# A change to a kernel

A Trainium2 kernel in Tile for eight cores. Each change is traced through the code before it is run; then its result is given, and at the end why.

## The inputs

From the reference program:

~~~python
kernel_name = 'mk_macaron_d1_jaxref_r4_59a067'
~~~

The reference program's inputs, by name, type and shape, before any split over the cores:

~~~text
L0_attn_x: bfloat16 [4, 2048, 256]
L0_attn_Wq: bfloat16 [256, 256]
L0_attn_Wk: bfloat16 [256, 256]
L0_attn_Wv: bfloat16 [256, 256]
L0_attn_Wproj: bfloat16 [256, 256]
L0_attn_lq1: bfloat16 [16]
L0_attn_lk1: bfloat16 [16]
L0_attn_lq2: bfloat16 [16]
L0_attn_lk2: bfloat16 [16]
L0_ffn_w_gate: bfloat16 [704, 256]
L0_ffn_w_up: bfloat16 [704, 256]
L0_ffn_w_down: bfloat16 [256, 704]
~~~

## The kernel

This version passes the check below.

~~~python
import math
import numpy as np
import concourse.bass as bass
import concourse.tile as tile
from concourse import mybir
F32 = mybir.dt.float32
BF = mybir.dt.bfloat16
I32 = mybir.dt.int32
I16 = mybir.dt.int16
ACT = mybir.ActivationFunctionType
OP = mybir.AluOpType
AX = mybir.AxisListType
LAMBDA_INIT = 0.8 - 0.6 * math.exp(-0.3 * 4)
RMS_EPS = float(np.finfo(np.float32).eps)
LN_EPS = 1e-5
GROUPS = [list(range(8))]
def input_shard_spec():
    return {
        "L0_attn_x": (("core_a", "core_b"), None, None),
        "L0_attn_Wq": ("hbm", None),
        "L0_attn_Wk": ("hbm", None),
        "L0_attn_Wv": ("hbm", None),
        "L0_ffn_w_down": (("core_a", "core_b", "hbm"), None),
    }
def kernel(tc, ins, outs):
    nc = tc.nc
    V, S, G, PE = nc.vector, nc.scalar, nc.gpsimd, nc.tensor
    x_in = ins["L0_attn_x"]
    out = outs[0]
    cst = tc.sbuf_pool(name="cst", bufs=1)
    wk = tc.sbuf_pool(name="wk", bufs=2)
    pp = tc.sbuf_pool(name="pp", bufs=6)
    ps_st = tc.psum_pool(name="ps_st", bufs=2)
    ps_pv = tc.psum_pool(name="ps_pv", bufs=2)
    ps_mm = tc.psum_pool(name="ps_mm", bufs=2)
    evp = tc.sbuf_pool(name="evp", bufs=2)
    with cst as cst, evp as evp, wk as wk, pp as pp, ps_st as ps_st, ps_pv as ps_pv, ps_mm as ps_mm:
        sp_pid = nc.sync.partition_id()
        pe_pid = nc.tensor.partition_id()
        sp_half = sp_pid % 2
        pe_half = pe_pid % 2
        pe_b = pe_pid // 2
        ident = cst.tile([128, 128], BF, name="ident")
        G.memset(ident[:], 0.0)
        G.affine_select(out=ident[:], in_=ident[:], compare_op=OP.not_equal, fill=1.0, base=0,
                        pattern=[[-1, 128]], channel_multiplier=1)
        cmask = cst.tile([128, 128], BF, name="cmask")
        G.memset(cmask[:], 1.0)
        G.affine_select(out=cmask[:], in_=cmask[:], compare_op=OP.is_ge, fill=0.0, base=0,
                        pattern=[[1, 128]], channel_multiplier=-1)
        inv = 1.0 / 10000.0 ** (np.arange(0, 16, 2, dtype=np.float32) / 16)
        fr = np.outer(np.arange(2048, dtype=np.float32), inv)
        c8, s8 = np.cos(fr), np.sin(fr)
        tab = np.concatenate([c8, c8, s8, -s8], axis=1).astype(np.float32)
        tab = tab.reshape(16, 128, 32).transpose(1, 0, 2).reshape(128, 16 * 32)
        sm = np.zeros((128, 2), np.float32)
        sm[(np.arange(128) // 16) % 2 == 0, 0] = 1.0
        sm[(np.arange(128) // 16) % 2 == 1, 1] = 1.0
        tab_d = nc.inline_tensor(np.ascontiguousarray(tab), name="rope_tab")
        sm_d = nc.inline_tensor(sm, name="slot_mask")
        rtab = cst.tile([128, 16, 32], BF, name="rtab")
        smask = cst.tile([128, 2], F32, name="smask")
        xo = []
        for c in range(4):
            t = cst.tile([128, 2, 256], BF, name=f"xo{c}")
            xo.append(t)
        wz = cst.tile([128, 704], BF, name="wz")
        V.memset(wz[:], 0.0)
        wg = ins["L0_ffn_w_gate"].rearrange("(b j) c -> b j c", j=16)
        wu = ins["L0_ffn_w_up"].rearrange("(b j) c -> b j c", j=16)
        for jj in range(2):
            nc.sync.dma_start(out=wz[jj * 44:(jj + 1) * 44, 0:256].unsqueeze(1), in_=wg[:, bass.ds(sp_pid * 2 + jj, 1), :])
            nc.sync.dma_start(out=wz[jj * 44:(jj + 1) * 44, 256:512].unsqueeze(1), in_=wu[:, bass.ds(sp_pid * 2 + jj, 1), :])
        nc.sync.dma_start(out=wz[96:128, :], in_=ins["L0_ffn_w_down"][:, :])
        for c in range(4):
            nc.sync.dma_start(
                out=xo[c][:],
                in_=x_in[0, bass.ds(sp_half * 256 + 512 * c, 256), :].rearrange("(t p) f -> p t f", p=128))
        wqkv = cst.tile([128, 3, 256], BF, name="wqkv")
        for i, n in enumerate(("L0_attn_Wq", "L0_attn_Wk")):
            src = ins[n][:, :].rearrange("(s g d) c -> s g d c", s=2, g=4)
            for s in range(2):
                for g in range(4):
                    p0 = 32 * g + 16 * s
                    S.dma_start(out=wqkv[p0:p0 + 16, i, :], in_=src[s, g])
        S.dma_start(out=wqkv[:, 2, :], in_=ins["L0_attn_Wv"][:, :])
        wpr = cst.tile([128, 2, 256], BF, name="wpr")
        S.dma_start(out=wpr[:], in_=ins["L0_attn_Wproj"][:, :].rearrange("(o p) c -> p o c", p=128))
        lqk = cst.tile([128, 4, 16], BF, name="lqk")
        for i, n in enumerate(("L0_attn_lq1", "L0_attn_lk1", "L0_attn_lq2", "L0_attn_lk2")):
            S.dma_start(out=lqk[:, i, :], in_=ins[n][:].unsqueeze(0).to_broadcast([128, 16]))
        G.dma_start(out=rtab[:].rearrange("p a b -> p (a b)"), in_=tab_d[:, :])
        G.dma_start(out=smask[:], in_=sm_d[:, :])
        def rsqrt(x, shape, tag, post=None):
            y = wk.tile(shape, F32, name=f"nr_y{tag}")
            a = wk.tile(shape, F32, name=f"nr_a{tag}")
            yi = y[:].bitcast(I32)
            V.tensor_scalar(yi, x.bitcast(I32), 1, None, op0=OP.logical_shift_right)
            V.tensor_scalar(yi, yi, -1.0, float(0x5F3759DF), op0=OP.mult, op1=OP.add)
            for it in range(2):
                V.tensor_tensor(a[:], y[:], y[:], op=OP.mult)
                V.scalar_tensor_tensor(a[:], a[:], -0.5, x, op0=OP.mult, op1=OP.mult)
                V.scalar_tensor_tensor(y[:], a[:], 1.5, y[:], op0=OP.add, op1=OP.mult)
            if post is not None:
                V.tensor_scalar(y[:], y[:], post, None, op0=OP.mult)
            return y
        def layernorm_stats(srcs, tag):
            T = len(srcs)
            st = wk.tile([128, T, 6], F32, name=f"ln_st{tag}")
            mv = wk.tile([128, T, 2], F32, name=f"ln_mv{tag}")
            ve = wk.tile([128, T], F32, name=f"ln_ve{tag}")
            for t in range(T):
                V.bn_stats(st[:, t, :], srcs[t])
                V.bn_aggr(mv[:, t, :], st[:, t, :])
            V.tensor_scalar(ve[:], mv[:, :, 1], LN_EPS, None, op0=OP.add)
            return mv, rsqrt(ve[:], [128, T], tag)
        def quant(h, T, nb, tag, floor):
            sh = [128, T, 16, nb]
            ab = wk.tile(sh, BF, name=f"q_ab{tag}")
            V.tensor_scalar(ab[:].bitcast(I16), h.bitcast(I16), 0x7FFF, None, op0=OP.bitwise_and)
            for w in (8, 4, 2, 1):
                V.tensor_tensor(ab[:, :, 0:w, :], ab[:, :, 0:w, :], ab[:, :, w:2 * w, :], op=OP.max)
            sc = wk.tile([128, T, nb], F32, name=f"q_sc{tag}")
            rs = wk.tile([128, T, nb], F32, name=f"q_rs{tag}")
            scb = wk.tile([128, T, 1, nb], BF, name=f"q_scb{tag}")
            rsb = wk.tile([128, T, 1, nb], BF, name=f"q_rsb{tag}")
            V.tensor_scalar(sc[:], ab[:, :, 0, :], 1.0 / 6.0, floor, op0=OP.mult, op1=OP.max)
            V.reciprocal(rs[:], sc[:])
            V.tensor_copy(scb[:, :, 0, :], sc[:])
            V.tensor_copy(rsb[:, :, 0, :], rs[:])
            e = wk.tile(sh, BF, name=f"q_e{tag}")
            V.tensor_tensor(h, h, rsb[:].to_broadcast(sh), op=OP.mult)
            V.tensor_scalar(e[:].bitcast(I16), h.bitcast(I16), 0x7F80, None, op0=OP.bitwise_and)
            V.tensor_scalar(e[:], e[:], 1.0, 96.0, op0=OP.max, op1=OP.mult)
            V.tensor_tensor(h, h, e[:], op=OP.add)
            V.tensor_tensor(h, h, e[:], op=OP.subtract)
            V.tensor_tensor(h, h, scb[:].to_broadcast(sh), op=OP.mult)
        wv3 = wz[:].rearrange("p (b j) -> p b j", j=16)
        wam = cst.tile([128, 44], F32, name="wam")
        wsc = cst.tile([128, 44], F32, name="wsc")
        wrs = cst.tile([128, 44], F32, name="wrs")
        wxn = cst.tile([128, 44, 16], F32, name="wxn")
        wm = cst.tile([128, 44, 16], F32, name="wm")
        V.tensor_reduce(wam[:], wv3, axis=AX.X, op=OP.max, apply_absolute_value=True)
        V.tensor_scalar(wsc[:], wam[:], 1.0 / 6.0, 1e-12, op0=OP.mult, op1=OP.max)
        V.reciprocal(wrs[:], wsc[:])
        V.tensor_scalar(wrs[:], wrs[:], 1.0 - 2.0 ** -22, None, op0=OP.mult)
        V.tensor_tensor(wxn[:], wv3, wrs[:].unsqueeze(2).to_broadcast([128, 44, 16]), op=OP.mult)
        V.tensor_scalar(wm[:].bitcast(I32), wxn[:].bitcast(I32), 0x7F800000, None, op0=OP.bitwise_and)
        V.tensor_scalar(wm[:], wm[:], 1.0, 1.5 * 2 ** 22, op0=OP.max, op1=OP.mult)
        V.tensor_tensor(wxn[:], wxn[:], wm[:], op=OP.add)
        V.tensor_tensor(wxn[:], wxn[:], wm[:], op=OP.subtract)
        wgu = cst.tile([128, 2, 16, 16], BF, name="wgu")
        wdn = cst.tile([128, 16, 44], BF, name="wdn")
        for gu in range(2):
            V.tensor_tensor(wgu[:, gu].rearrange("p j b -> p b j"), wxn[:, gu * 16:(gu + 1) * 16, :],
                            wsc[:, gu * 16:(gu + 1) * 16].unsqueeze(2).to_broadcast([128, 16, 16]), op=OP.mult)
        V.tensor_tensor(wdn[96:128].rearrange("p j b -> p b j"), wxn[96:128],
                        wsc[96:128].unsqueeze(2).to_broadcast([32, 44, 16]), op=OP.mult)
        wloc = cst.tile([128, 544], BF, name="wloc")
        wall = cst.tile([128, 8, 544], BF, name="wall")
        G.memset(wloc[:], 0.0)
        pt = ps_mm.tile([128, 2, 2, 88], BF, name="mm")
        for kt in range(2):
            for gu in range(2):
                PE.transpose(pt[:, kt, gu, :], wgu[0:88, gu, 8 * kt:8 * kt + 8, :].rearrange("p j b -> p (j b)"), ident[0:88, 0:88])
        S.copy(wloc[:, 0:352], pt[:].rearrange("p a b c -> p (a b c)"))
        pt = ps_mm.tile([128, 6, 32], BF, name="mm")
        wdf = wdn[96:128].rearrange("p j b -> p (j b)")
        for kt in range(6):
            n = 128 if kt < 5 else 64
            PE.transpose(pt[0:n, kt, :], wdf[:, kt * 128:kt * 128 + n], ident[96:128, 96:128])
        S.copy(wloc[:, 352:512], pt[:, 0:5, :].rearrange("p a b -> p (a b)"))
        S.copy(wloc[0:64, 512:544], pt[0:64, 5, :])
        def bcast(dst, src):
            with tc.collective(replica_groups=GROUPS, shared_outs=[dst[:]], sems=1) as cc:
                inc = cc.remote_dma_broadcast_einops(dst[:], src[:], remote_sem=cc.sems[0], repeat="R p f -> S p R f")
                cc.wait_inc(cc.sems[0], inc, acquire=[dst[:]])
        bcast(wall, wloc)
        wT = cst.tile([128, 2, 384], BF, name="wT")
        wpT = cst.tile([128, 2, 256], BF, name="wpT")
        def attn_weights():
            for ct in range(2):
                pt = ps_mm.tile([128, 3, 128], BF, name="mm")
                for i in range(3):
                    PE.transpose(pt[:, i, :], wqkv[:, i, ct * 128:(ct + 1) * 128], ident[:])
                S.copy(wT[:, ct, 0:256], pt[:, 0:2, :].rearrange("p a b -> p (a b)"))
                vs = wk.tile([128, 4], F32, name="vs")
                vf = wk.tile([128, 4, 32], F32, name="vf")
                V.tensor_copy(vf[:], pt[:, 2, :].rearrange("p (h e) -> p h e", e=32))
                V.tensor_reduce(vs[:], vf[:], axis=AX.X, op=OP.add)
                V.tensor_scalar(vs[:], vs[:], 1.0 / 32.0, None, op0=OP.mult)
                V.tensor_tensor(wT[:, ct, 256:384].rearrange("p (h e) -> p h e", e=32), vf[:],
                                vs[:].unsqueeze(2).to_broadcast([128, 4, 32]), op=OP.subtract)
            for ct in range(2):
                pt = ps_mm.tile([128, 2, 128], BF, name="mm")
                for o in range(2):
                    PE.transpose(pt[:, o, :], wpr[:, o, ct * 128:(ct + 1) * 128], ident[:])
                S.copy(wpT[:, ct, :], pt[:].rearrange("p a b -> p (a b)"))
        lam = cst.tile([128, 1], F32, name="lam")
        def lam_calc():
            lp = cst.tile([128, 2, 16], F32, name="lp")
            ls = cst.tile([128, 2], F32, name="ls")
            lv = lqk[:].rearrange("p (a b) d -> p a b d", b=2)
            V.tensor_tensor(lp[:], lv[:, :, 0, :], lv[:, :, 1, :], op=OP.mult)
            V.tensor_reduce(ls[:], lp[:], axis=AX.X, op=OP.add)
            S.activation(ls[:], ls[:], ACT.Exp)
            V.tensor_tensor(lam[:], ls[:, 0:1], ls[:, 1:2], op=OP.subtract)
            V.tensor_scalar(lam[:], lam[:], LAMBDA_INIT, None, op0=OP.add)
        def ffn(srcs, emit_out, tag):
            mv, rstd = layernorm_stats(srcs, "f")
            xq = wk.tile([128, 2, 16, 16], BF, name="xq")
            for t in range(2):
                V.tensor_scalar(xq[:, t], srcs[t].rearrange("p (b j) -> p j b", j=16),
                                mv[:, t, 0:1], rstd[:, t:t + 1], op0=OP.subtract, op1=OP.mult)
            quant(xq[:], 2, 16, "x", 1e-12)
            xqT = wk.tile([128, 2, 256], BF, name="xqT")
            pt = ps_mm.tile([128, 2, 256], BF, name="mm")
            xf = xq[:].rearrange("p t j b -> p t (j b)")
            for t in range(2):
                for kt in range(2):
                    PE.transpose(pt[:, kt, t * 128:(t + 1) * 128], xf[:, t, kt * 128:(kt + 1) * 128], ident[:])
            V.tensor_copy(xqT[:], pt[:])
            for t in range(2):
                h = wk.tile([128, 16, 44], BF, name="h")
                hf = h[:].rearrange("p j b -> p (j b)")
                for pc in range(2):
                    pg = ps_mm.tile([128, 352], F32, name="mm")
                    pu = ps_mm.tile([128, 352], F32, name="mm")
                    for gu, pt in ((0, pg), (1, pu)):
                        for kt in range(2):
                            o = kt * 176 + gu * 88
                            PE.matmul(pt[:], xqT[:, kt, t * 128:(t + 1) * 128], wall[:, 4 * pc:4 * pc + 4, o:o + 88],
                                      start=(kt == 0), stop=(kt == 1))
                    th = wk.tile([128, 352], BF, name="th")
                    S.activation(th[:], pg[:], ACT.Tanh, scale=0.5)
                    V.scalar_tensor_tensor(th[:], th[:], 1.0, pg[:], op0=OP.add, op1=OP.mult)
                    V.tensor_tensor(hf[:, pc * 352:(pc + 1) * 352], th[:], pu[:], op=OP.mult)
                quant(h[:].unsqueeze(1), 1, 44, "h", 2e-12)
                pt = ps_mm.tile([128, 6, 128], BF, name="mm")
                hT = wk.tile([128, 6, 128], BF, name="hT")
                for kt in range(6):
                    n = 128 if kt < 5 else 64
                    PE.transpose(pt[0:n, kt, :], hf[:, kt * 128:kt * 128 + n], ident[:])
                V.tensor_copy(hT[:, 0:5, :], pt[:, 0:5, :])
                V.tensor_copy(hT[0:64, 5, :], pt[0:64, 5, :])
                py = ps_mm.tile([128, 256], F32, name="mm")
                for kt in range(6):
                    n = 128 if kt < 5 else 64
                    PE.matmul(py[:], hT[0:n, kt, :], wall[0:n, :, 352 + kt * 32:352 + kt * 32 + 32],
                              start=(kt == 0), stop=(kt == 5))
                emit_out(t, py)
        x1 = [cst.tile([128, 2, 256], F32, name=f"x1_{c}") for c in range(4)]
        ev1 = {}
        ev2 = {}
        ev3 = {}
        def ffn1(c):
            def emit(t, py):
                V.scalar_tensor_tensor(x1[c][:, t, :], py[:], 0.25, xo[c][:, t, :], op0=OP.mult, op1=OP.add)
            ffn([xo[c][:, t, :] for t in range(2)], emit, "1")
            mv, rstd = layernorm_stats([x1[c][:, t, :] for t in range(2)], "a")
            xn = wk.tile([128, 2, 256], BF, name="xn")
            mine = wk.tile([128, 512], BF, name="mine1")
            pt = ps_mm.tile([128, 2, 256], BF, name="mm")
            for t in range(2):
                V.tensor_scalar(xn[:, t, :], x1[c][:, t, :], mv[:, t, 0:1], rstd[:, t:t + 1], op0=OP.subtract, op1=OP.mult)
                for ct in range(2):
                    PE.transpose(pt[:, ct, t * 128:(t + 1) * 128], xn[:, t, ct * 128:(ct + 1) * 128], ident[:])
            V.tensor_copy(mine[:], pt[:].rearrange("p a b -> p (a b)"))
            ev1[c] = evp.tile([128, 8, 512], BF, name="ev1")
            bcast(ev1[c], mine)
        qT = [cst.tile([128, 512], BF, name=f"qT{c}") for c in range(4)]
        kT = [[cst.tile([128, 512], BF, name=f"kT{c}_{s}") for s in range(2)] for c in range(4)]
        va = [cst.tile([128, 4, 4, 33], BF, name=f"va{c}") for c in range(4)]
        def qkv(c):
            G.memset(va[c][:, :, :, 32:33], 1.0)
            qk = wk.tile([128, 4, 16, 16], BF, name="qk")
            for rt in range(4):
                pq = ps_mm.tile([128, 384], F32, name="mm")
                for ct in range(2):
                    o = ct * 256 + (rt % 2) * 128
                    PE.matmul(pq[:], ev1[c][:, bass.ds(pe_b * 2 + rt // 2, 1), o:o + 128].rearrange("p a b -> p (a b)"),
                              wT[:, ct, :], start=(ct == 0), stop=(ct == 1))
                V.tensor_copy(qk[:, rt].rearrange("p m d -> p (m d)"), pq[:, 0:256])
                V.tensor_copy(va[c][:, rt, :, 0:32], pq[:, 256:384].rearrange("p (h e) -> p h e", e=32))
            sq = wk.tile([128, 4, 16, 16], BF, name="sq")
            ss = wk.tile([128, 64], F32, name="ss")
            V.tensor_tensor(sq[:], qk[:], qk[:], op=OP.mult)
            V.tensor_reduce(ss[:].rearrange("p (a b) -> p a b", b=16), sq[:], axis=AX.X, op=OP.add)
            V.tensor_scalar(ss[:], ss[:], 1.0 / 16.0, RMS_EPS, op0=OP.mult, op1=OP.add)
            r = rsqrt(ss[:], [128, 64], "qk")
            fl = "p t m d -> p (t m) d"
            qn = wk.tile([128, 4, 16, 16], BF, name="qn")
            t2 = wk.tile([128, 4, 16, 16], BF, name="t2")
            V.tensor_tensor(qn[:].rearrange(fl), qk[:].rearrange(fl), r[:].unsqueeze(2).to_broadcast([128, 64, 16]), op=OP.mult)
            tb = rtab[:, 4 * c:4 * c + 4, :].unsqueeze(2)
            G.tensor_tensor(t2[:, :, :, 0:8], qn[:, :, :, 8:16], tb[:, :, :, 16:24].to_broadcast([128, 4, 16, 8]), op=OP.mult)
            G.tensor_tensor(t2[:, :, :, 8:16], qn[:, :, :, 0:8], tb[:, :, :, 24:32].to_broadcast([128, 4, 16, 8]), op=OP.mult)
            G.tensor_tensor(qk[:], qn[:], tb[:, :, :, 0:16].to_broadcast([128, 4, 16, 16]), op=OP.mult)
            G.tensor_tensor(qk[:], qk[:], t2[:], op=OP.add)
            for i in range(2):
                pt = ps_mm.tile([128, 512], BF, name="mm")
                for rt in range(4):
                    PE.transpose(pt[:, rt * 128:(rt + 1) * 128], qk[:, rt, i * 8:(i + 1) * 8, :].rearrange("p m d -> p (m d)"), ident[:])
                if i == 0:
                    V.tensor_copy(qT[c][:], pt[:])
                else:
                    for s in range(2):
                        V.tensor_scalar(kT[c][s][:], pt[:], smask[:, s:s + 1], None, op0=OP.mult)
        def attn(c):
            oc = wk.tile([128, 4, 4, 32], F32, name="oc")
            dd = wk.tile([128, 4, 4], F32, name="dd")
            for h in range(4):
                s = h // 2
                pv = ps_pv.tile([128, 4, 2, 33], F32, name="pv")
                groups = [[(kb, 0, 512, 0)] for kb in range(4 * c)]
                groups += [[(4 * c, 0, 512, 0)], [(4 * c + 1, 0, 384, 128), (4 * c + 3, 384, 128, 384)], [(4 * c + 2, 0, 256, 256)]]
                n_pv = sum(2 * (w // 128) for g in groups for (_, _, w, _) in g)
                done = 0
                for gr in groups:
                    st = ps_st.tile([128, 2, 512], F32, name="st")
                    W = sum(w for (_, _, w, _) in gr)
                    for (kb, co, w, q0) in gr:
                        for i in range(2):
                            g = 32 * (2 * (h % 2) + i)
                            PE.matmul(st[:, i, co:co + w], kT[kb // 4][s][g:g + 32, (kb % 4) * 128:(kb % 4 + 1) * 128],
                                      qT[c][g:g + 32, q0:q0 + w], start=True, stop=True)
                    p = pp.tile([128, 2, 512], BF, name="p")
                    S.activation(p[:, :, 0:W], st[:, :, 0:W], ACT.Exp, scale=0.25)
                    for (kb, co, w, q0) in gr:
                        if kb >= 4 * c:
                            G.tensor_tensor(p[:, :, co:co + 128], p[:, :, co:co + 128],
                                            cmask[:].unsqueeze(1).to_broadcast([128, 2, 128]), op=OP.mult)
                    for (kb, co, w, q0) in gr:
                        for i in range(2):
                            for tt in range(w // 128):
                                t = q0 // 128 + tt
                                PE.matmul(pv[:, t, i, :], p[:, i, co + tt * 128:co + (tt + 1) * 128], va[kb // 4][:, kb % 4, h, :],
                                          start=(done == 0), stop=(done == n_pv - 1))
                                done += 1
                ov = wk.tile([128, 4, 2, 33], F32, name="ov")
                V.tensor_copy(ov[:], pv[:])
                dl = wk.tile([128, 4, 1], F32, name="dl")
                tb_ = wk.tile([128, 4, 32], F32, name="tb")
                V.tensor_scalar(dl[:], ov[:, :, 0, 32:33], lam[:, 0:1], None, op0=OP.mult)
                V.tensor_tensor(dd[:, :, h:h + 1], ov[:, :, 0, 32:33], ov[:, :, 1, 32:33], op=OP.mult)
                V.tensor_tensor(oc[:, :, h, :], ov[:, :, 0, 0:32], ov[:, :, 1, 32:33].to_broadcast([128, 4, 32]), op=OP.mult)
                V.tensor_tensor(tb_[:], ov[:, :, 1, 0:32], dl[:].to_broadcast([128, 4, 32]), op=OP.mult)
                V.tensor_tensor(oc[:, :, h, :], oc[:, :, h, :], tb_[:], op=OP.subtract)
            osq = wk.tile([128, 16, 32], F32, name="osq")
            ovr = wk.tile([128, 16], F32, name="ovr")
            ocf = oc[:].rearrange("p t h e -> p (t h) e")
            ddf = dd[:].rearrange("p t h -> p (t h)")
            V.tensor_tensor(osq[:], ocf, ocf, op=OP.mult)
            V.tensor_reduce(ovr[:], osq[:], axis=AX.X, op=OP.add)
            V.tensor_tensor(ddf, ddf, ddf, op=OP.mult)
            V.tensor_scalar(ddf, ddf, 32.0 * LN_EPS, None, op0=OP.mult)
            V.tensor_tensor(ovr[:], ovr[:], ddf, op=OP.add)
            r = rsqrt(ovr[:], [128, 16], "o", post=math.sqrt(32.0) * (1.0 - LAMBDA_INIT))
            on = wk.tile([128, 16, 32], BF, name="on")
            V.tensor_tensor(on[:], ocf, r[:].unsqueeze(2).to_broadcast([128, 16, 32]), op=OP.mult)
            mine = wk.tile([128, 512], BF, name="mine2")
            pt = ps_mm.tile([128, 512], BF, name="mm")
            for t in range(4):
                PE.transpose(pt[:, t * 128:(t + 1) * 128], on[:, 4 * t:4 * t + 4, :].rearrange("p h e -> p (h e)"), ident[:])
            V.tensor_copy(mine[:], pt[:])
            ev2[c] = evp.tile([128, 8, 512], BF, name="ev2")
            bcast(ev2[c], mine)
        def ffn2(c):
            x2 = wk.tile([128, 2, 256], F32, name="x2")
            for t in range(2):
                py = ps_mm.tile([128, 256], F32, name="mm")
                for hh in range(2):
                    PE.matmul(py[:], ev2[c][:, bass.ds(pe_b * 2 + hh, 1), bass.ds(pe_half * 256 + t * 128, 128)].rearrange("p a b -> p (a b)"),
                              wpT[:, hh, :], start=(hh == 0), stop=(hh == 1))
                V.tensor_tensor(x2[:, t, :], x1[c][:, t, :], py[:], op=OP.add)
            fo = wk.tile([128, 512], BF, name="fo")
            def emit(t, py):
                V.scalar_tensor_tensor(fo[:, t * 256:(t + 1) * 256], py[:], 0.25, x2[:, t, :], op0=OP.mult, op1=OP.add)
            ffn([x2[:, t, :] for t in range(2)], emit, "2")
            ev3[c] = evp.tile([128, 8, 512], BF, name="ev3")
            bcast(ev3[c], fo)
            ov = out[:, :, :].rearrange("b (c h t p) f -> c b h p t f", c=4, h=2, t=2)
            for b in range(4):
                for h in range(2):
                    nc.sync.dma_start(out=ov[c, b, h], in_=ev3[c][:, 2 * b + h, :].rearrange("p (t f) -> p t f", t=2))
        ffn1(0)
        attn_weights()
        lam_calc()
        qkv(0)
        ffn1(1)
        qkv(1)
        attn(0)
        ffn1(2)
        qkv(2)
        attn(1)
        ffn2(0)
        ffn1(3)
        qkv(3)
        attn(2)
        ffn2(1)
        attn(3)
        ffn2(2)
        ffn2(3)
~~~

## The check

Each version is built for the chip and then run in the instruction-level simulator with its race detector on. The run must end, and the outputs must be finite and agree with the reference within bounds. A version can fail by a data race, a semaphore race, a deadlock, NaN or inf, wrong values, a read of memory that it has not written, or a refusal by the build. The simulator fills memory that was never written with NaN and refuses most reads of bytes that still belong to an earlier tile. Tile gives a tile its slot at its first write; tiles of one tag take their slots in the order in which the code first writes them, while other ready work may be reordered; a deadlock over slots is found when the kernel is built.

## Change 1, to the kernel above

~~~diff
--- before.py
+++ after.py
@@ -7,6 +7,7 @@
 BF = mybir.dt.bfloat16
 I32 = mybir.dt.int32
 I16 = mybir.dt.int16
+F16 = mybir.dt.float16
 ACT = mybir.ActivationFunctionType
 OP = mybir.AluOpType
 AX = mybir.AxisListType
@@ -31,8 +32,8 @@
     wk = tc.sbuf_pool(name="wk", bufs=2)
     pp = tc.sbuf_pool(name="pp", bufs=6)
     ps_st = tc.psum_pool(name="ps_st", bufs=2)
-    ps_pv = tc.psum_pool(name="ps_pv", bufs=2)
-    ps_mm = tc.psum_pool(name="ps_mm", bufs=2)
+    ps_pv = tc.psum_pool(name="ps_pv", bufs=1)
+    ps_mm = tc.psum_pool(name="ps_mm", bufs=3)
     evp = tc.sbuf_pool(name="evp", bufs=2)
     with cst as cst, evp as evp, wk as wk, pp as pp, ps_st as ps_st, ps_pv as ps_pv, ps_mm as ps_mm:
         sp_pid = nc.sync.partition_id()
@@ -44,22 +45,19 @@
         G.memset(ident[:], 0.0)
         G.affine_select(out=ident[:], in_=ident[:], compare_op=OP.not_equal, fill=1.0, base=0,
                         pattern=[[-1, 128]], channel_multiplier=1)
-        cmask = cst.tile([128, 128], BF, name="cmask")
-        G.memset(cmask[:], 1.0)
-        G.affine_select(out=cmask[:], in_=cmask[:], compare_op=OP.is_ge, fill=0.0, base=0,
-                        pattern=[[1, 128]], channel_multiplier=-1)
+        qkr = []
+        for i in range(2):
+            t = cst.tile([128, 4, 2, 8, 32], BF, name=f"qkr{i}")
+            qkr.append(t)
+            G.memset(t[:, :, :, :, 16:32], 0.0)
+            G.memset(t[:, :, 1, :, 16:17], 1.0)
         inv = 1.0 / 10000.0 ** (np.arange(0, 16, 2, dtype=np.float32) / 16)
         fr = np.outer(np.arange(2048, dtype=np.float32), inv)
         c8, s8 = np.cos(fr), np.sin(fr)
         tab = np.concatenate([c8, c8, s8, -s8], axis=1).astype(np.float32)
         tab = tab.reshape(16, 128, 32).transpose(1, 0, 2).reshape(128, 16 * 32)
-        sm = np.zeros((128, 2), np.float32)
-        sm[(np.arange(128) // 16) % 2 == 0, 0] = 1.0
-        sm[(np.arange(128) // 16) % 2 == 1, 1] = 1.0
         tab_d = nc.inline_tensor(np.ascontiguousarray(tab), name="rope_tab")
-        sm_d = nc.inline_tensor(sm, name="slot_mask")
         rtab = cst.tile([128, 16, 32], BF, name="rtab")
-        smask = cst.tile([128, 2], F32, name="smask")
         xo = []
         for c in range(4):
             t = cst.tile([128, 2, 256], BF, name=f"xo{c}")
@@ -78,11 +76,7 @@
                 in_=x_in[0, bass.ds(sp_half * 256 + 512 * c, 256), :].rearrange("(t p) f -> p t f", p=128))
         wqkv = cst.tile([128, 3, 256], BF, name="wqkv")
         for i, n in enumerate(("L0_attn_Wq", "L0_attn_Wk")):
-            src = ins[n][:, :].rearrange("(s g d) c -> s g d c", s=2, g=4)
-            for s in range(2):
-                for g in range(4):
-                    p0 = 32 * g + 16 * s
-                    S.dma_start(out=wqkv[p0:p0 + 16, i, :], in_=src[s, g])
+            S.dma_start(out=wqkv[:, i, :], in_=ins[n][:, :])
         S.dma_start(out=wqkv[:, 2, :], in_=ins["L0_attn_Wv"][:, :])
         wpr = cst.tile([128, 2, 256], BF, name="wpr")
         S.dma_start(out=wpr[:], in_=ins["L0_attn_Wproj"][:, :].rearrange("(o p) c -> p o c", p=128))
@@ -90,7 +84,6 @@
         for i, n in enumerate(("L0_attn_lq1", "L0_attn_lk1", "L0_attn_lq2", "L0_attn_lk2")):
             S.dma_start(out=lqk[:, i, :], in_=ins[n][:].unsqueeze(0).to_broadcast([128, 16]))
         G.dma_start(out=rtab[:].rearrange("p a b -> p (a b)"), in_=tab_d[:, :])
-        G.dma_start(out=smask[:], in_=sm_d[:, :])
         def rsqrt(x, shape, tag, post=None):
             y = wk.tile(shape, F32, name=f"nr_y{tag}")
             a = wk.tile(shape, F32, name=f"nr_a{tag}")
@@ -116,40 +109,31 @@
             return mv, rsqrt(ve[:], [128, T], tag)
         def quant(h, T, nb, tag, floor):
             sh = [128, T, 16, nb]
-            ab = wk.tile(sh, BF, name=f"q_ab{tag}")
-            V.tensor_scalar(ab[:].bitcast(I16), h.bitcast(I16), 0x7FFF, None, op0=OP.bitwise_and)
-            for w in (8, 4, 2, 1):
-                V.tensor_tensor(ab[:, :, 0:w, :], ab[:, :, 0:w, :], ab[:, :, w:2 * w, :], op=OP.max)
-            sc = wk.tile([128, T, nb], F32, name=f"q_sc{tag}")
-            rs = wk.tile([128, T, nb], F32, name=f"q_rs{tag}")
-            scb = wk.tile([128, T, 1, nb], BF, name=f"q_scb{tag}")
-            rsb = wk.tile([128, T, 1, nb], BF, name=f"q_rsb{tag}")
-            V.tensor_scalar(sc[:], ab[:, :, 0, :], 1.0 / 6.0, floor, op0=OP.mult, op1=OP.max)
-            V.reciprocal(rs[:], sc[:])
-            V.tensor_copy(scb[:, :, 0, :], sc[:])
-            V.tensor_copy(rsb[:, :, 0, :], rs[:])
-            e = wk.tile(sh, BF, name=f"q_e{tag}")
-            V.tensor_tensor(h, h, rsb[:].to_broadcast(sh), op=OP.mult)
-            V.tensor_scalar(e[:].bitcast(I16), h.bitcast(I16), 0x7F80, None, op0=OP.bitwise_and)
-            V.tensor_scalar(e[:], e[:], 1.0, 96.0, op0=OP.max, op1=OP.mult)
-            V.tensor_tensor(h, h, e[:], op=OP.add)
-            V.tensor_tensor(h, h, e[:], op=OP.subtract)
-            V.tensor_tensor(h, h, scb[:].to_broadcast(sh), op=OP.mult)
+            am = wk.tile([128, T, nb], F32, name=f"q_am{tag}")
+            sc = wk.tile([128, T, 1, nb], BF, name=f"q_sc{tag}")
+            rs = wk.tile([128, T, 1, nb], BF, name=f"q_rs{tag}")
+            xn = wk.tile(sh, F16, name=f"q_xn{tag}")
+            V.tensor_reduce(am[:], h.rearrange("p t j b -> p t b j"), axis=AX.X, op=OP.max, apply_absolute_value=True)
+            V.tensor_scalar(sc[:, :, 0, :], am[:], 2.0 ** 14 / 6.0, floor * 2.0 ** 14, op0=OP.mult, op1=OP.max)
+            with nc.allow_low_precision(reason="block scale in bf16"):
+                V.reciprocal(rs[:], sc[:])
+            V.tensor_tensor(xn[:], h, rs[:].to_broadcast(sh), op=OP.mult)
+            xi = xn[:].bitcast(I16)
+            V.tensor_scalar(xi, xi, 255, None, op0=OP.add)
+            V.tensor_scalar(xi, xi, -512, None, op0=OP.bitwise_and)
+            V.tensor_tensor(h, xn[:], sc[:].to_broadcast(sh), op=OP.mult)
         wv3 = wz[:].rearrange("p (b j) -> p b j", j=16)
         wam = cst.tile([128, 44], F32, name="wam")
         wsc = cst.tile([128, 44], F32, name="wsc")
         wrs = cst.tile([128, 44], F32, name="wrs")
-        wxn = cst.tile([128, 44, 16], F32, name="wxn")
-        wm = cst.tile([128, 44, 16], F32, name="wm")
+        wxn = cst.tile([128, 44, 16], F16, name="wxn")
         V.tensor_reduce(wam[:], wv3, axis=AX.X, op=OP.max, apply_absolute_value=True)
-        V.tensor_scalar(wsc[:], wam[:], 1.0 / 6.0, 1e-12, op0=OP.mult, op1=OP.max)
+        V.tensor_scalar(wsc[:], wam[:], 2.0 ** 14 / 6.0, 1e-12 * 2.0 ** 14, op0=OP.mult, op1=OP.max)
         V.reciprocal(wrs[:], wsc[:])
-        V.tensor_scalar(wrs[:], wrs[:], 1.0 - 2.0 ** -22, None, op0=OP.mult)
         V.tensor_tensor(wxn[:], wv3, wrs[:].unsqueeze(2).to_broadcast([128, 44, 16]), op=OP.mult)
-        V.tensor_scalar(wm[:].bitcast(I32), wxn[:].bitcast(I32), 0x7F800000, None, op0=OP.bitwise_and)
-        V.tensor_scalar(wm[:], wm[:], 1.0, 1.5 * 2 ** 22, op0=OP.max, op1=OP.mult)
-        V.tensor_tensor(wxn[:], wxn[:], wm[:], op=OP.add)
-        V.tensor_tensor(wxn[:], wxn[:], wm[:], op=OP.subtract)
+        wxi = wxn[:].bitcast(I16)
+        V.tensor_scalar(wxi, wxi, 255, None, op0=OP.add)
+        V.tensor_scalar(wxi, wxi, -512, None, op0=OP.bitwise_and)
         wgu = cst.tile([128, 2, 16, 16], BF, name="wgu")
         wdn = cst.tile([128, 16, 44], BF, name="wdn")
         for gu in range(2):
@@ -207,11 +191,16 @@
             S.activation(ls[:], ls[:], ACT.Exp)
             V.tensor_tensor(lam[:], ls[:, 0:1], ls[:, 1:2], op=OP.subtract)
             V.tensor_scalar(lam[:], lam[:], LAMBDA_INIT, None, op0=OP.add)
-        def ffn(srcs, emit_out, tag):
+        def evac(onact, dst, src):
+            if onact:
+                S.copy(dst, src)
+            else:
+                V.tensor_copy(dst, src)
+        def ffn(srcs, emit_out, onact, wide, silu):
             mv, rstd = layernorm_stats(srcs, "f")
             xq = wk.tile([128, 2, 16, 16], BF, name="xq")
             for t in range(2):
-                V.tensor_scalar(xq[:, t], srcs[t].rearrange("p (b j) -> p j b", j=16),
+                (V if wide else G).tensor_scalar(xq[:, t], srcs[t].rearrange("p (b j) -> p j b", j=16),
                                 mv[:, t, 0:1], rstd[:, t:t + 1], op0=OP.subtract, op1=OP.mult)
             quant(xq[:], 2, 16, "x", 1e-12)
             xqT = wk.tile([128, 2, 256], BF, name="xqT")
@@ -220,60 +209,68 @@
             for t in range(2):
                 for kt in range(2):
                     PE.transpose(pt[:, kt, t * 128:(t + 1) * 128], xf[:, t, kt * 128:(kt + 1) * 128], ident[:])
-            V.tensor_copy(xqT[:], pt[:])
+            evac(onact, xqT[:], pt[:])
             for t in range(2):
                 h = wk.tile([128, 16, 44], BF, name="h")
                 hf = h[:].rearrange("p j b -> p (j b)")
                 for pc in range(2):
-                    pg = ps_mm.tile([128, 352], F32, name="mm")
-                    pu = ps_mm.tile([128, 352], F32, name="mm")
+                    if wide:
+                        pgu = ps_st.tile([128, 2, 512], F32, name="st")
+                        pg, pu = pgu[:, 0, 0:352], pgu[:, 1, 0:352]
+                    else:
+                        pg = ps_mm.tile([128, 352], F32, name="mm")[:]
+                        pu = ps_mm.tile([128, 352], F32, name="mm")[:]
                     for gu, pt in ((0, pg), (1, pu)):
                         for kt in range(2):
                             o = kt * 176 + gu * 88
-                            PE.matmul(pt[:], xqT[:, kt, t * 128:(t + 1) * 128], wall[:, 4 * pc:4 * pc + 4, o:o + 88],
+                            PE.matmul(pt, xqT[:, kt, t * 128:(t + 1) * 128], wall[:, 4 * pc:4 * pc + 4, o:o + 88],
                                       start=(kt == 0), stop=(kt == 1))
                     th = wk.tile([128, 352], BF, name="th")
-                    S.activation(th[:], pg[:], ACT.Tanh, scale=0.5)
-                    V.scalar_tensor_tensor(th[:], th[:], 1.0, pg[:], op0=OP.add, op1=OP.mult)
-                    V.tensor_tensor(hf[:, pc * 352:(pc + 1) * 352], th[:], pu[:], op=OP.mult)
-                quant(h[:].unsqueeze(1), 1, 44, "h", 2e-12)
+                    if silu:
+                        S.activation(th[:], pg, ACT.Silu)
+                    else:
+                        S.activation(th[:], pg, ACT.Tanh, scale=0.5)
+                        V.scalar_tensor_tensor(th[:], th[:], 1.0, pg, op0=OP.add, op1=OP.mult)
+                    V.tensor_tensor(hf[:, pc * 352:(pc + 1) * 352], th[:], pu, op=OP.mult)
+                quant(h[:].unsqueeze(1), 1, 44, "h", 1e-12 if silu else 2e-12)
                 pt = ps_mm.tile([128, 6, 128], BF, name="mm")
                 hT = wk.tile([128, 6, 128], BF, name="hT")
                 for kt in range(6):
                     n = 128 if kt < 5 else 64
                     PE.transpose(pt[0:n, kt, :], hf[:, kt * 128:kt * 128 + n], ident[:])
-                V.tensor_copy(hT[:, 0:5, :], pt[:, 0:5, :])
-                V.tensor_copy(hT[0:64, 5, :], pt[0:64, 5, :])
+                evac(onact, hT[:, 0:5, :], pt[:, 0:5, :])
+                evac(onact, hT[0:64, 5, :], pt[0:64, 5, :])
                 py = ps_mm.tile([128, 256], F32, name="mm")
                 for kt in range(6):
                     n = 128 if kt < 5 else 64
                     PE.matmul(py[:], hT[0:n, kt, :], wall[0:n, :, 352 + kt * 32:352 + kt * 32 + 32],
                               start=(kt == 0), stop=(kt == 5))
-                emit_out(t, py)
+                emit_out(t, py, 0.5 if silu else 0.25)
         x1 = [cst.tile([128, 2, 256], F32, name=f"x1_{c}") for c in range(4)]
         ev1 = {}
         ev2 = {}
         ev3 = {}
         def ffn1(c):
-            def emit(t, py):
-                V.scalar_tensor_tensor(x1[c][:, t, :], py[:], 0.25, xo[c][:, t, :], op0=OP.mult, op1=OP.add)
-            ffn([xo[c][:, t, :] for t in range(2)], emit, "1")
+            def emit(t, py, f):
+                V.scalar_tensor_tensor(x1[c][:, t, :], py[:], f, xo[c][:, t, :], op0=OP.mult, op1=OP.add)
+            ffn([xo[c][:, t, :] for t in range(2)], emit, c < 3, c == 0, c == 0)
             mv, rstd = layernorm_stats([x1[c][:, t, :] for t in range(2)], "a")
             xn = wk.tile([128, 2, 256], BF, name="xn")
             mine = wk.tile([128, 512], BF, name="mine1")
             pt = ps_mm.tile([128, 2, 256], BF, name="mm")
             for t in range(2):
-                V.tensor_scalar(xn[:, t, :], x1[c][:, t, :], mv[:, t, 0:1], rstd[:, t:t + 1], op0=OP.subtract, op1=OP.mult)
+                (V if c == 0 else G).tensor_scalar(xn[:, t, :], x1[c][:, t, :], mv[:, t, 0:1], rstd[:, t:t + 1], op0=OP.subtract, op1=OP.mult)
                 for ct in range(2):
                     PE.transpose(pt[:, ct, t * 128:(t + 1) * 128], xn[:, t, ct * 128:(ct + 1) * 128], ident[:])
-            V.tensor_copy(mine[:], pt[:].rearrange("p a b -> p (a b)"))
+            evac(c < 3, mine[:], pt[:].rearrange("p a b -> p (a b)"))
             ev1[c] = evp.tile([128, 8, 512], BF, name="ev1")
             bcast(ev1[c], mine)
-        qT = [cst.tile([128, 512], BF, name=f"qT{c}") for c in range(4)]
-        kT = [[cst.tile([128, 512], BF, name=f"kT{c}_{s}") for s in range(2)] for c in range(4)]
+        qT = [cst.tile([128, 2, 512], BF, name=f"qT{c}") for c in range(4)]
+        kT = [cst.tile([128, 2, 512], BF, name=f"kT{c}") for c in range(4)]
         va = [cst.tile([128, 4, 4, 33], BF, name=f"va{c}") for c in range(4)]
+        for c in range(4):
+            G.memset(va[c][:, :, :, 32:33], 1.0)
         def qkv(c):
-            G.memset(va[c][:, :, :, 32:33], 1.0)
             qk = wk.tile([128, 4, 16, 16], BF, name="qk")
             for rt in range(4):
                 pq = ps_mm.tile([128, 384], F32, name="mm")
@@ -282,7 +279,7 @@
                     PE.matmul(pq[:], ev1[c][:, bass.ds(pe_b * 2 + rt // 2, 1), o:o + 128].rearrange("p a b -> p (a b)"),
                               wT[:, ct, :], start=(ct == 0), stop=(ct == 1))
                 V.tensor_copy(qk[:, rt].rearrange("p m d -> p (m d)"), pq[:, 0:256])
-                V.tensor_copy(va[c][:, rt, :, 0:32], pq[:, 256:384].rearrange("p (h e) -> p h e", e=32))
+                evac(c < 2, va[c][:, rt, :, 0:32], pq[:, 256:384].rearrange("p (h e) -> p h e", e=32))
             sq = wk.tile([128, 4, 16, 16], BF, name="sq")
             ss = wk.tile([128, 64], F32, name="ss")
             V.tensor_tensor(sq[:], qk[:], qk[:], op=OP.mult)
@@ -294,27 +291,27 @@
             t2 = wk.tile([128, 4, 16, 16], BF, name="t2")
             V.tensor_tensor(qn[:].rearrange(fl), qk[:].rearrange(fl), r[:].unsqueeze(2).to_broadcast([128, 64, 16]), op=OP.mult)
             tb = rtab[:, 4 * c:4 * c + 4, :].unsqueeze(2)
-            G.tensor_tensor(t2[:, :, :, 0:8], qn[:, :, :, 8:16], tb[:, :, :, 16:24].to_broadcast([128, 4, 16, 8]), op=OP.mult)
-            G.tensor_tensor(t2[:, :, :, 8:16], qn[:, :, :, 0:8], tb[:, :, :, 24:32].to_broadcast([128, 4, 16, 8]), op=OP.mult)
-            G.tensor_tensor(qk[:], qn[:], tb[:, :, :, 0:16].to_broadcast([128, 4, 16, 16]), op=OP.mult)
-            G.tensor_tensor(qk[:], qk[:], t2[:], op=OP.add)
+            E = V if c == 0 else G
+            E.tensor_tensor(t2[:, :, :, 0:8], qn[:, :, :, 8:16], tb[:, :, :, 16:24].to_broadcast([128, 4, 16, 8]), op=OP.mult)
+            E.tensor_tensor(t2[:, :, :, 8:16], qn[:, :, :, 0:8], tb[:, :, :, 24:32].to_broadcast([128, 4, 16, 8]), op=OP.mult)
+            E.tensor_tensor(qk[:], qn[:], tb[:, :, :, 0:16].to_broadcast([128, 4, 16, 16]), op=OP.mult)
+            qr = qkr[c % 2]
+            E.tensor_tensor(qr[:].rearrange("p t i m d -> p t (i m) d")[:, :, :, 0:16], qk[:], t2[:], op=OP.add)
             for i in range(2):
-                pt = ps_mm.tile([128, 512], BF, name="mm")
-                for rt in range(4):
-                    PE.transpose(pt[:, rt * 128:(rt + 1) * 128], qk[:, rt, i * 8:(i + 1) * 8, :].rearrange("p m d -> p (m d)"), ident[:])
-                if i == 0:
-                    V.tensor_copy(qT[c][:], pt[:])
-                else:
-                    for s in range(2):
-                        V.tensor_scalar(kT[c][s][:], pt[:], smask[:, s:s + 1], None, op0=OP.mult)
+                pt = ps_mm.tile([128, 2, 512], BF, name="mm")
+                for mg in range(2):
+                    for rt in range(4):
+                        PE.transpose(pt[:, mg, rt * 128:(rt + 1) * 128],
+                                     qr[:, rt, i, 4 * mg:4 * mg + 4, :].rearrange("p m d -> p (m d)"), ident[:])
+                evac(c < 2 or i == 0 and c < 3, (qT[c] if i == 0 else kT[c])[:], pt[:])
         def attn(c):
             oc = wk.tile([128, 4, 4, 32], F32, name="oc")
             dd = wk.tile([128, 4, 4], F32, name="dd")
             for h in range(4):
-                s = h // 2
+                mg = h // 2
                 pv = ps_pv.tile([128, 4, 2, 33], F32, name="pv")
-                groups = [[(kb, 0, 512, 0)] for kb in range(4 * c)]
-                groups += [[(4 * c, 0, 512, 0)], [(4 * c + 1, 0, 384, 128), (4 * c + 3, 384, 128, 384)], [(4 * c + 2, 0, 256, 256)]]
+                groups = [[(4 * c, 0, 512, 0)], [(4 * c + 1, 0, 384, 128), (4 * c + 3, 384, 128, 384)], [(4 * c + 2, 0, 256, 256)]]
+                groups += [[(kb, 0, 512, 0)] for kb in range(4 * c)]
                 n_pv = sum(2 * (w // 128) for g in groups for (_, _, w, _) in g)
                 done = 0
                 for gr in groups:
@@ -323,14 +320,14 @@
                     for (kb, co, w, q0) in gr:
                         for i in range(2):
                             g = 32 * (2 * (h % 2) + i)
-                            PE.matmul(st[:, i, co:co + w], kT[kb // 4][s][g:g + 32, (kb % 4) * 128:(kb % 4 + 1) * 128],
-                                      qT[c][g:g + 32, q0:q0 + w], start=True, stop=True)
+                            PE.matmul(st[:, i, co:co + w], kT[kb // 4][g:g + 32, mg, (kb % 4) * 128:(kb % 4 + 1) * 128],
+                                      qT[c][g:g + 32, mg, q0:q0 + w], start=True, stop=True)
                     p = pp.tile([128, 2, 512], BF, name="p")
                     S.activation(p[:, :, 0:W], st[:, :, 0:W], ACT.Exp, scale=0.25)
                     for (kb, co, w, q0) in gr:
                         if kb >= 4 * c:
-                            G.tensor_tensor(p[:, :, co:co + 128], p[:, :, co:co + 128],
-                                            cmask[:].unsqueeze(1).to_broadcast([128, 2, 128]), op=OP.mult)
+                            G.affine_select(out=p[:, :, co:co + 128], in_=p[:, :, co:co + 128], compare_op=OP.is_ge, fill=0.0,
+                                            base=0, pattern=[[0, 2], [1, 128]], channel_multiplier=-1)
                     for (kb, co, w, q0) in gr:
                         for i in range(2):
                             for tt in range(w // 128):
@@ -342,11 +339,12 @@
                 V.tensor_copy(ov[:], pv[:])
                 dl = wk.tile([128, 4, 1], F32, name="dl")
                 tb_ = wk.tile([128, 4, 32], F32, name="tb")
-                V.tensor_scalar(dl[:], ov[:, :, 0, 32:33], lam[:, 0:1], None, op0=OP.mult)
-                V.tensor_tensor(dd[:, :, h:h + 1], ov[:, :, 0, 32:33], ov[:, :, 1, 32:33], op=OP.mult)
-                V.tensor_tensor(oc[:, :, h, :], ov[:, :, 0, 0:32], ov[:, :, 1, 32:33].to_broadcast([128, 4, 32]), op=OP.mult)
-                V.tensor_tensor(tb_[:], ov[:, :, 1, 0:32], dl[:].to_broadcast([128, 4, 32]), op=OP.mult)
-                V.tensor_tensor(oc[:, :, h, :], oc[:, :, h, :], tb_[:], op=OP.subtract)
+                E = G if c < 3 else V
+                E.tensor_scalar(dl[:], ov[:, :, 0, 32:33], lam[:, 0:1], None, op0=OP.mult)
+                E.tensor_tensor(dd[:, :, h:h + 1], ov[:, :, 0, 32:33], ov[:, :, 1, 32:33], op=OP.mult)
+                E.tensor_tensor(oc[:, :, h, :], ov[:, :, 0, 0:32], ov[:, :, 1, 32:33].to_broadcast([128, 4, 32]), op=OP.mult)
+                E.tensor_tensor(tb_[:], ov[:, :, 1, 0:32], dl[:].to_broadcast([128, 4, 32]), op=OP.mult)
+                E.tensor_tensor(oc[:, :, h, :], oc[:, :, h, :], tb_[:], op=OP.subtract)
             osq = wk.tile([128, 16, 32], F32, name="osq")
             ovr = wk.tile([128, 16], F32, name="ovr")
             ocf = oc[:].rearrange("p t h e -> p (t h) e")
@@ -364,7 +362,7 @@
             for t in range(4):
                 PE.transpose(pt[:, t * 128:(t + 1) * 128], on[:, 4 * t:4 * t + 4, :].rearrange("p h e -> p (h e)"), ident[:])
             V.tensor_copy(mine[:], pt[:])
-            ev2[c] = evp.tile([128, 8, 512], BF, name="ev2")
+            ev2[c] = evp.tile([128, 8, 512], BF, name="ev2", bufs=3)
             bcast(ev2[c], mine)
         def ffn2(c):
             x2 = wk.tile([128, 2, 256], F32, name="x2")
@@ -375,9 +373,9 @@
                               wpT[:, hh, :], start=(hh == 0), stop=(hh == 1))
                 V.tensor_tensor(x2[:, t, :], x1[c][:, t, :], py[:], op=OP.add)
             fo = wk.tile([128, 512], BF, name="fo")
-            def emit(t, py):
-                V.scalar_tensor_tensor(fo[:, t * 256:(t + 1) * 256], py[:], 0.25, x2[:, t, :], op0=OP.mult, op1=OP.add)
-            ffn([x2[:, t, :] for t in range(2)], emit, "2")
+            def emit(t, py, f):
+                V.scalar_tensor_tensor(fo[:, t * 256:(t + 1) * 256], py[:], f, x2[:, t, :], op0=OP.mult, op1=OP.add)
+            ffn([x2[:, t, :] for t in range(2)], emit, c == 3, c == 3, c == 3)
             ev3[c] = evp.tile([128, 8, 512], BF, name="ev3")
             bcast(ev3[c], fo)
             ov = out[:, :, :].rearrange("b (c h t p) f -> c b h p t f", c=4, h=2, t=2)
@@ -388,17 +386,17 @@
         attn_weights()
         lam_calc()
         qkv(0)
+        attn(0)
         ffn1(1)
         qkv(1)
-        attn(0)
+        attn(1)
         ffn1(2)
         qkv(2)
-        attn(1)
-        ffn2(0)
+        attn(2)
         ffn1(3)
         qkv(3)
-        attn(2)
+        ffn2(0)
+        attn(3)
         ffn2(1)
-        attn(3)
         ffn2(2)
         ffn2(3)
~~~

### Trace

1. Hunks in order.
   - `F16` is added.
   - Pools: `ps_pv` goes from 2 to 1, `ps_mm` from 2 to 3.
   - `cmask`, `smask` and `sm_d` go. Two `qkr` tiles [128,4,2,8,32] BF come, with memsets.
   - Wq and Wk load by one DMA each, in natural row order.
   - `quant` and the weight quantiser round on fp16 bits.
   - `evac`; `ffn` gains `onact, wide, silu`; `wide` borrows tag `st`.
   - `ffn1` may use G for the normalisation.
   - `qT`, `kT` become [128,2,512]; `va` memsets move ahead.
   - `qkv` rotates into `qkr[c % 2]` and transposes in two groups.
   - `attn`: diagonal groups first, `affine_select` mask, tail on G for c<3, `ev2` has `bufs=3`.
   - `ffn2` passes flags; the call order changes.

2. PSUM banks. `st` is 2*512*4 = 4096 B, two banks, times 2 is 4. `pv` is 4*2*33*4 = 1056 B, one bank. `mm` at 3 gives 3. The sum is 8 of 8. The largest `mm` tile is the new `[128, 2, 512]` BF, 2048 B, exactly one bank. It fits.

3. SBUF. cst: qkr 8192, x1 8192, qT 8192, kT 8192, wall 8704, va 4224, xo 4096 and the rest near 13.5 KB give about 63.3 KB. evp: (2+3+2)*8192 = 57344. wk is about 31.6 KB times 2. pp is 12288. The total is near 196 KB in decimal bytes against about 213000 usable, so the margin is about 16 KB.

4. Head order. The old load put source block m=4s+g at row 32g+16s, and `smask` picked s. Now m stays natural. `qr[:, rt, i, 4 * mg:4 * mg + 4, :]` flattens 4*32 = 128 columns, so head part m lands at partition 32*(m%4) of plane m//4. Head h reads `mg = h // 2` and `g = 32 * (2 * (h % 2) + i)`, so m = 4*(h//2)+2*(h%2)+i = 2h+i. For h=0: 0,1; h=2: 4,5; h=3: 6,7. The old reading with s=h//2 and g=2*(h%2)+i gave the same m.

5. Padding. The contraction runs over 32 partitions, of which 16 hold data. `G.memset(t[:, :, :, :, 16:32], 0.0)` covers the rest; then `G.memset(t[:, :, 1, :, 16:17], 1.0)` puts 1 in k. Does the 1 leak into the scores? Its partner is q's d=16, which stays 0 (plane i=0), so the term is 1*0 = 0. The write `"p t i m d -> p t (i m) d"` merges strides 256 and 32 (8*32=256), covers 16 rows for 4 t, and touches only 0:16. The pads survive qkv(2) and qkv(3). The two memsets overlap on the same partitions of one engine, and Tile tracks that WAW.

6. Reuse of `qkr[0]` at c=2: the writer on G must follow the transposes of c=0. Both are accesses of one live tile, so Tile gives the WAR wait. For c=0 the writer is V, on columns that G's memsets do not write.

7. Quantiser numbers. sc = amax*2^14/6, so xn = x/sc reaches 6*2^-14. In fp16, 2^-14 has bits 0x0400, 6*2^-14 is 0x0E00, and 0.5*2^-14 is subnormal 0x0200. One step of 512 is half a unit below 2, a unit between 2 and 4, two units above: the e2m1 grid. Adding 255 then masking with -512 (0xFE00) sends remainder 256 to 511, hence down, and 257 to 512, hence up. Ties go toward zero, which the old weight factor `1.0 - 2.0 ** -22` also arranged. Activations previously tied to even; exact ties are sparse enough to move little.

8. Does a negative value break this? Bits 0x8000|m as int16 are -32768+m; adding 255 raises m. -0 gives -32513, masked to -32768. Nothing saturates, and fp32 arithmetic is exact below 2^24, as the Trainium skill's VectorE page says. The mask is a separate instruction, so arithmetic and bitwise operations are not mixed.

9. With rs a bf16 reciprocal, the top value may be 6*(1+2^-8), still far under the tie at 7, and rounds to 6. Zero blocks in rows 88 to 95 give wsc=1.6e-8, wrs finite, xn=0: no NaN. The bf16 output of `reciprocal` stands inside `allow_low_precision`. How the builder encodes the integer immediates 255 and -512 is not printed; taken as integers in the destination dtype they work.

10. SiLU scaling. The tanh form gives 2*silu*u, floor 2e-12, factor 0.25. The Silu form gives silu*u, floor 1e-12, `0.5 if silu`. The products agree. Silu is a listed function of ScalarE.

11. `wide`: `pgu[:, 0, 0:352]` and `pgu[:, 1, 0:352]` lie in separate banks, 1408 B each, so the `start` of pu does not clear pg's bits. Each is two matmuls, the first with start. Two trips of pc fill both `st` slots; the t=1 trips wait for V's reads of t=0, which depend on nothing later. In the narrow path pg and pu take 2 of 3 slots.

12. Engine legality. G gets `xo`, `x1`, `x2`, `ov`, `p`, `qn`, all in SBUF, never PSUM. `ov` comes from `V.tensor_copy(ov[:], pv[:])`. `evac` reads PSUM from ScalarE or VectorE only. In `hT`, rows 64:128 of kt=5 stay unwritten, and the matmul reads `hT[0:n, kt, :]` with n=64.

13. Mask. `pattern=[[0, 2], [1, 128]]`, multiplier -1: keeps column j where j-p >= 0, for both i. This equals cmask. It applies at co=0 for 4c, 4c+1, 4c+2 and at 384 for 4c+3, each the q block of its own kb.

14. pv accumulation. At c=0 group 1 is kb=0, w=512, writing all 8 (t,i) regions. Only done==0 starts; it clears the bank, and the other seven find clear bits and overwrite. Later groups add. n_pv for c=0 is 8+6+2+4=20; stop falls at 19. For c=3, 12 more groups add 96, giving 116. With one pv slot, h+1's first matmul waits for the copy of h, which needs h's matmuls.

15. Slots of evp. ev2[0], ev2[1], ev2[2] fill three slots after attn(0), attn(1), attn(2). Then `ffn2(0)` reads ev2[0] before `attn(3)` claims its slot. ev1[2] needs ev1[0], read in qkv(0); ev1[3] needs ev1[1], read in qkv(1). ev3[2] needs ev3[0]'s output DMAs. All releases precede claims in code order, identical on all cores, and the collective names `shared_outs`. No cycle shows.

16. Reads before writes after the reorder. attn(0) reads `lam`, from lam_calc() earlier; kT[0], qT[0], va[0] from qkv(0). attn(3) needs kT[0..3] after qkv(3). ffn2(3) needs ev2[3] and x1[3]. The `va` ones are set before any qkv. Removed names `cmask`, `smask` have no remaining use.

17. Weighing. No definite fault is found. The riskiest new access is the int16 rounding on fp16 bits, closed by `V.tensor_scalar(xi, xi, -512, None, op0=OP.bitwise_and)` on an exact grid; next is the padded contraction, closed by the zero memset of q's pad. Remaining doubt is the integer immediates and small rounding shifts. The forecast is that the version passes.

Verdict before the run: it passes the check (chance of passing: 80 in 100).

### Result

The version passed the check.

## Why change 1 passed

A near version deadlocked:

~~~text
concourse.bass_interp.DeadlockException: Deadlock detected!
Tile ev2_2286 (needed by I-2287, InstRemoteDMABroadcastHostgenTriggerAnt from kernel.py::160) is waiting for a slot of tag 'ev2' (without tag= or offset=, a tile's tag is its name) of pool 'evp' (bufs=2); all of that tag's slots are held by ev2_1397, ev2_716.
If the tiles on a line above must be live at the same time, raise bufs= for their tag or give some of them another tag.
Core 0, ins I-2289, InstRemoteDMABroadcastHostgenTriggerAnt from kernel.py::161 deadlocked waiting for instruction I-2287, InstRemoteDMABroadcastHostgenTriggerAnt from kernel.py::160 to complete in instruction I-2289
[cut]
~~~

From that version to this one:

~~~diff
--- before.py
+++ after.py
@@ -363,5 +363,5 @@
                 PE.transpose(pt[:, t * 128:(t + 1) * 128], on[:, 4 * t:4 * t + 4, :].rearrange("p h e -> p (h e)"), ident[:])
             V.tensor_copy(mine[:], pt[:])
-            ev2[c] = evp.tile([128, 8, 512], BF, name="ev2")
+            ev2[c] = evp.tile([128, 8, 512], BF, name="ev2", bufs=3)
             bcast(ev2[c], mine)
         def ffn2(c):
~~~

The near version shows one place where this change can break: the slot count of `ev2`, because the call order changed. In the old order `ffn2(0)` came before `attn(2)`. Now `attn(0)`, `attn(1)` and `attn(2)` each fill an `ev2` tile before `ffn2(0)`, whose matmuls read `ev2[c]` and so free the first one. Three tiles must be live together.

`ev2[c] = evp.tile([128, 8, 512], BF, name="ev2", bufs=3)` gives each a slot. The fourth claim, in `attn(3)`, follows `ffn2(0)` in the code, so its slot can come free.

The near version differs only in lacking `bufs=3`, so the pool's `bufs=2` applies. Its message says that `ev2_2286` waits for a slot while `ev2_1397` and `ev2_716` hold both. These are likely the tiles of chunks 2, 1 and 0.

Why ready work could not rescue it is likely this: `ffn2(0)` first writes an `mm` tile, tiles of one tag are first written in code order, and `qkv(3)`'s `mm` tiles stand before it. Those need `ev1[3]`, whose broadcast is traced after the blocked one. The message confirms that one broadcast instruction waits on another but does not show the whole chain.

The deciding rule for the slots, that tiles of one tag claim them at first write in code order, is stated under "The check"; the message confirms the shortage.

On a chip. No chip run of this version is shown, and a pass in the simulator leaves that open.

The trace in hindsight. The forecast was right. Step 15 decided it: it counted `ev2[0]`, `ev2[1]`, `ev2[2]` in three slots and put `ffn2(0)` before `attn(3)`'s claim. It did not spell out that two slots would block.

Step 9 is false in "the top value may be 6*(1+2^-8)". Both `sc` and `rs` are rounded to bf16, each by up to 2^-8 relative, so the bound is about 6*(1+2^-7), or 6.05. That is still under the tie at 7.

The result settles the two doubts left open in steps 7, 9 and 17: the build takes the immediates 255 and -512, and the rounding shifts stay within the bounds.

To carry over. When calls are reordered so that several producers run before the first consumer, count the tiles of each rotating tag that are live at once. Compare that count with the tag's `bufs`, and check that each release comes before the claim that needs it.
